# A change to a kernel

A Trainium2 kernel in raw Bass for eight cores. Each change is traced through the code before it is run; then its result is given, and at the end why.

## The inputs

From the reference program:

~~~python
kernel_name = 'mk_decoder_postln_d2_seqx_r8_5637a0'
~~~

The reference program's inputs, by name, type and shape, before any split over the cores:

~~~text
x: float32 [32, 64, 128]
ctx_1024: float32 [32, 64, 128]
mask_BxS2_bf1: bool [32, 64]
L0_attn_Wq: float32 [128, 128]
L0_attn_bq: float32 [128]
L0_attn_Wk: float32 [128, 128]
L0_attn_bk: float32 [128]
L0_attn_Wv: float32 [128, 128]
L0_attn_bv: float32 [128]
L0_xattn_Wq: float32 [128, 128]
L0_xattn_bq: float32 [128]
L0_xattn_Wk: float32 [128, 128]
L0_xattn_bk: float32 [128]
L0_xattn_Wv: float32 [128, 128]
L0_xattn_bv: float32 [128]
L0_xattn_Wo: float32 [128, 128]
L0_xattn_bo: float32 [128]
L0_ffn_Wq: float32 [128, 128]
L0_ffn_bq: float32 [128]
L0_ffn_Wk: float32 [128, 128]
L0_ffn_bk: float32 [128]
L0_ffn_Wv: float32 [128, 128]
L0_ffn_bv: float32 [128]
L0_ffn_Wo: float32 [128, 128]
L0_ffn_bo: float32 [128]
L0_ffn_Wg: float32 [128, 8]
L0_ffn_bg: float32 [8]
L0_ffn_W1: float32 [8, 128, 512]
L0_ffn_b1: float32 [8, 512]
L0_ffn_W2: float32 [8, 512, 128]
L0_ffn_b2: float32 [8, 128]
L1_attn_w_qkv: float32 [128, 384]
L1_attn_b_qkv: float32 [384]
L1_attn_w_out: float32 [128, 128]
L1_attn_b_out: float32 [128]
L1_xattn_Wq: float32 [128, 128]
L1_xattn_bq: float32 [128]
L1_xattn_Wk: float32 [128, 128]
L1_xattn_bk: float32 [128]
L1_xattn_Wv: float32 [128, 128]
L1_xattn_bv: float32 [128]
L1_xattn_Wo: float32 [128, 128]
L1_xattn_bo: float32 [128]
L1_xattn_g0: float32 [128]
L1_xattn_b0: float32 [128]
L1_xattn_g1: float32 [128]
L1_xattn_b1: float32 [128]
L1_ffn_router_w: float32 [8, 128]
L1_ffn_w_gate: float32 [8, 256, 128]
L1_ffn_w_up: float32 [8, 256, 128]
L1_ffn_w_down: float32 [8, 128, 256]
~~~

## The kernel

This version passes the check below. Parts that the changes do not touch are left out, as marked.

~~~python
from contextlib import ExitStack
import concourse.bass as bass
from concourse import mybir
F32 = mybir.dt.float32
F16 = mybir.dt.float16
BF16 = mybir.dt.bfloat16
U8 = mybir.dt.uint8
ALU = mybir.AluOpType
ACT = mybir.ActivationFunctionType
AX = mybir.AxisListType.X
P = 128
D = 128
SEQ = 64
BATCH = 32
CORES = 8
CORE_SEQS = BATCH // CORES
TOKENS = CORE_SEQS * SEQ
TILES = TOKENS // P
PAIR = P // SEQ
HEADS = 16
HD = D // HEADS
GROUPS = 4
GH = HEADS // GROUPS
HALF = HEADS // 2 * SEQ
VW = HD + 1
E = 8
D0 = 512 // P
F1 = 256 // P
INNER = (D0, F1)
BANK = 512
RING = 4
HIDDEN = 6
BIASES, BIASED = 8, 3
LAG = 4
EPS = 1e-5
MHA_SCALE = float(HD) ** -0.5
ONE_SCALE = float(D) ** -0.5
ROPE_SCALE = 0.125
MASKED = -1e8
ATT = [["0q", "0k", "0v", "row 0v"],
# ... lines 41 to 44 left out
def att_width(name):
    return E if "gate" in name else D
W_OF = {}
W_PARTS = [0]
for part in ATT:
    at = W_PARTS[-1]
# ... lines 51 to 54 left out
W_ATT = W_PARTS[-1]
# ... lines 56 to 60 left out
W_MIX = W_DN1 + E * F1 * D
LOAD, PART = 2048, 512
COLS = ["0q", "0k", "0q partner", "0k partner", "m0k", "m2k", "m0q", "1q", "1k", "m1q", "m1k", "m2q", "m0v", "m1v"]
C_OF = {name: n for n, name in enumerate(COLS)}
C_B1 = len(COLS)
N_COLS = C_B1 + E * D0
K_ID, K_ROPE, K_BLOCK, K_GROUP = 0, P, P + SEQ, P + SEQ + GH
K_SIGN = K_GROUP + GROUPS
K_IOTA = K_SIGN + 1
K_ROPE_Q = K_IOTA + E
N_CONST = K_ROPE_Q + SEQ
H_X, H_CONST = 0, TOKENS
H_COLS = H_CONST + N_CONST
N_HEAD = H_COLS + N_COLS
CLOCK = {"start": (5, 0), "x0T": (1, 1), "v0": (2, 2), "o0": (1, 1), "v2ctx": (3, 3), "xT": (1, 1), "q": (1, 1), "m0.o": (0, 2),
# ... lines 76 to 78 left out
    def __init__(self, sem, steps, inc=1):
        self.sem, self.steps, self.inc, self.given = sem, list(steps), inc, 0
        self.value = {x: (n + 1) * inc for n, x in enumerate(self.steps)}
        assert len(self.value) == len(self.steps)
    def after(self, step):
        return self.sem, self.value[step]
    def done(self, step):
        assert self.steps[self.given] == step, (self.steps[self.given], step)
        self.given += 1
        return self.sem, self.inc
def tensor_steps():
    first = ["x0T", "qk0", "v0", "ctxT", "s0", "kctx", "pT0", "o0", "v2ctx"]
    heads = {m: [f"m{m}.xT", f"m{m}.q", f"m{m}.s0", f"m{m}.s1", f"m{m}.pT0", f"m{m}.pT1", f"m{m}.o", f"m{m}.oT", f"m{m}.w"]
             for m in range(3)}
    heads[1].insert(2, "m1.kv")
    heads[2].insert(2, "m2.qt")
    second = ["x2T", "qk1", "v1", "s1", "pT1", "o1", "w1", "zT", "g0", "gT", "gb"]
    return first + heads[0] + second + heads[1] + heads[2] + ["x6T", "g1"]
def q_by_scalar(m, i):
    return m == 1 or i == 1
def pt1_by_scalar(m, i):
    return m == 2 or i == 0
def scalar_steps(i):
    first = ["x0T", "ctxT", "p0", "k2", "pT0"]
    heads = {m: [f"m{m}.xT"] + [f"m{m}.q"] * q_by_scalar(m, i) + [f"m{m}.p0"] + ([f"m{m}.p1", f"m{m}.pt0"] if i else [f"m{m}.pt0", f"m{m}.p1"]) + [f"m{m}.pt1"] * pt1_by_scalar(m, i)
             + [f"m{m}.oT"] for m in range(3)}
    norm = {n: [f"{n}.ln", f"{n}.rstd"] for n in ("l0", "l1", "l2", "l3")}
    second = ["x2T", "q1", "p1", "pT1", "o1", "zT", "z16", "g0", "gT"]
    return (first + norm["l0"] + heads[0] + norm["l1"] + second + norm["l2"] + heads[1] + norm["l3"] + heads[2]
            + ["gelu", "x16", "x6T"])
def vector_steps(i):
    def norm(n, pool=False, affine=False):
        return [f"{n}.stats", f"{n}.var"] + [f"{n}.ve"] * pool + [f"{n}.a"] * affine + [n]
    first = ["q0", "k0", "v0", "nm0", "k0ctx", "vctx", "rec0", "y0"]
    heads = {m: [f"m{m}.q"] * (not q_by_scalar(m, i)) + ["m1.kbd", "m1.v"] * (m == 1) + ["m2.qt"] * (m == 2)
             + [f"m{m}.mx0", f"m{m}.sc0", f"m{m}.mx1", f"m{m}.sc1"] + [f"m{m}.pt1"] * (not pt1_by_scalar(m, i))
             + [f"m{m}.den", f"m{m}.o"] + ["m2.oq"] * (m == 2) for m in range(3)}
    second = ["k1", "v1", "xb", "nm1", "rec1", "z", "z16", "gnm", "grec", "gates0", "yx", "yb"]
    return (first + norm("l0") + ["v2ctx"] + heads[0] + norm("l1") + second + norm("l2") + heads[1] + norm("l3")
            + heads[2] + norm("la", True, True) + ["m2.shift", "m2.y"] + norm("lb", True, True) + norm("l4", True)
            + ["x16"] + norm("l5", True))
def pool_steps():
    return ["k0", "k2", "la", "lb", "l4", "l5"]
def build(nc, t):
    ctx = ExitStack()
    with ctx:
        def sb(name, shape, dt=F32):
            return ctx.enter_context(nc.sbuf_tensor(name, shape, dt))
        def sem(name):
            return ctx.enter_context(nc.semaphore(name))
        watt = sb("watt", [P, W_ATT])
        wmix32 = sb("wmix32", [P, W_MIX])
        wmix = sb("wmix", [P, 2, W_MIX], F16)
        head = sb("head", [P, N_HEAD])
        b2 = sb("b2", [E, D])
        rot = sb("rot", [P, 2 * D])
        first_row = sb("first_row", [P, P])
        first_row16 = sb("first_row16", [P, SEQ], BF16)
        eps = sb("eps", [P, 1])
        half = sb("half", [P, 1])
        idle = sb("idle", [P, BANK], F16)
        kmask8 = sb("kmask8", [P, TOKENS], U8)
        kmask = sb("kmask", [P, TILES, P])
        ctx_low = sb("ctx_low", [P, TILES, P])
        seq_any = sb("seq_any", [P, TILES * PAIR])
        amask = sb("amask", [P, TILES, P], BF16)
        cs = sb("cs", [P, TILES, D])
        ys = sb("ys", [P, TILES, D])
        zs = sb("zs", [P, TILES, D])
        xT = sb("xT", [P, TILES, P])
        ctxT = sb("ctxT", [P, TILES, P])
# ... lines 150 to 152 left out
        qz = sb("qz", [P, TILES, GROUPS, P])
        kT = sb("kT", [P, TILES, P])
        kbd = [sb(f"kbd{m}", [P, TILES, GH, P]) for m in range(3)]
        vpad = [sb(f"vpad{m}", [P, TILES, PAIR, HEADS // 2, 2, VW]) for m in range(3)]
        v1 = sb("v1", [SEQ, TILES, PAIR, D])
        probs = sb("probs", [P, TILES, 2, HALF])
        pt = sb("pt", [P, TILES, 2, HALF])
        p1 = sb("p1", [P, TILES, SEQ])
        p1T = sb("p1T", [SEQ, TILES, P])
        oT = sb("oT", [P, TILES, P])
        os_ = sb("os", [P, TILES, HEADS, HD])
        qt = sb("qt", [P, TILES, D])
        mx = sb("mx", [P, TILES, 2, HEADS // 2])
        rden = sb("rden", [P, TILES, HEADS])
        sm = sb("sm", [P, TILES, 4])
        stats = sb("stats", [P, TILES, 6])
        mv = sb("mv", [P, TILES, 2])
        ve = sb("ve", [P, TILES, 1])
        rstd = sb("rstd", [P, TILES, 1])
        ge = sb("ge", [P, TILES, E])
        gates = sb("gates", [P, 2, TILES, E])
        gatesT = sb("gatesT", [E, TILES, P])
        gw = sb("gw", [P, 12, TILES, E])
        gm = sb("gm", [P, 8, TILES])
        x16 = sb("x16", [P, 2, 2, TOKENS], F16)
        h32 = sb("h32", [P, HIDDEN, TOKENS])
        h16 = sb("h16", [P, HIDDEN, 2, TOKENS], F16)
        banks = {x: [ctx.enter_context(nc.psum_tensor(f"bank_{x}{i}", [P, BANK], F32)) for i in range(TILES)] for x in "abcx"}
# ... lines 181 to 187 left out
        filled, rotated, masked, idle_filled = sem("filled"), sem("rotated"), sem("masked"), sem("idle_filled")
        wmix_lo = Signal(sem("wmix_lo"), parts)
        pe_did = [Signal(sem(f"tensor_did{i}"), tensor_steps()) for i in range(TILES)]
        act_did = [Signal(sem(f"scalar_did{i}"), scalar_steps(i)) for i in range(TILES)]
        dve_did = [Signal(sem(f"vector_did{i}"), vector_steps(i)) for i in range(TILES)]
# ... lines 193 to 210 left out
        def h32_after(c):
            return (h32_by_vector if c in h32_by_vector.value else h32_by_scalar).after(c)
        def lo_after(c):
            return (lo_by_v if c in lo_by_v.value else lo_by_pool).after(c)
        def used_after(c):
            f, n = c
            return h_used.after(c) if c in h_used.value else y_full.after((f, n // INNER[f]))
        def lockstep(chain):
            live = [chain(i) for i in range(TILES)]
            while live:
                live = [c for c in live if next(c, "ended") != "ended"]
        xs = head[:, H_X:H_X + TOKENS].rearrange("p (t d) -> p t d", t=TILES)
        kc = head[:, H_CONST:H_CONST + N_CONST]
        cols = head[:, H_COLS:H_COLS + N_COLS]
        def weight(name):
            return watt[:, W_OF[name]:W_OF[name] + att_width(name)]
        def parity(ap, u):
            return ap.rearrange("p (j u i) -> p u j i", u=2, i=HD)[:, u]
        def row(name):
            return weight("row " + name)
        def col(name):
            return cols[:, C_OF[name]:C_OF[name] + 1]
        def at_bank(x, i, a=0, n=P):
            return banks[x][i][:, a:a + n]
        def scores(i, hb):
            return banks["ab"[hb]][i][:].rearrange("p (h k) -> p h k", k=SEQ)
        def attended(i):
            return at_bank("b", i, 0, HEADS * VW).rearrange("p (h w) -> p h w", h=HEADS)
        def up_bank(n):
            return banks["ab"[n % 2]][n % RING // 2]
        def y_bank(e):
            return banks["x"][e % 2][:, 0:TOKENS]
        def by_seq(ap):
            return ap.rearrange("p (s k) -> p s k", s=PAIR)
        def blocks(ap):
            return ap.unsqueeze(1).broadcast_to([P, GH, P])
        block_mask = kc[:, K_BLOCK:K_BLOCK + GH].unsqueeze(2).broadcast_to([P, GH, P])
        group_mask = kc[:, K_GROUP:K_GROUP + GROUPS].unsqueeze(2).broadcast_to([P, GROUPS, P])
        @block.sync
# ... lines 250 to 264 left out
        def _(pe):
            mm = nc.tensor.matmul
            def transpose(out, src, n=P):
                return nc.tensor.transpose(out, src, kc[0:n, K_ID:K_ID + n])
            def prod3(out, left, right, first=True, last=True, check=False):
                mm(out, left(0), right(0), start=first, stop=False, skip_group_check=check)
                mm(out, left(0), right(1), start=False, stop=False, skip_group_check=check)
                return mm(out, left(1), right(0), start=False, stop=last, skip_group_check=check)
            def keep_clock(step, i, x="a"):
                for _ in range(CLOCK[step][i]):
                    mm(banks[x][i][:], idle[:, 0:P], idle[:], start=True, stop=True)
            def project(out, name, src):
                return mm(out, weight(name), src, start=True, stop=True)
            def with_bias(out, name):
                mm(out, first_row[:], row(name), start=True, stop=False)
            def project_tokens(out, src, name):
                return mm(out, src, weight(name), start=True, stop=True)
            def values_of(out, name, src):
                for b in range(PAIR):
                    for u in range(2):
                        last = mm(out[64 * u:64 * u + 64, b * 64:(b + 1) * 64], src[:, b * SEQ:(b + 1) * SEQ], parity(weight(name), u),
                                  start=True, stop=True)
                return last
            def single(i, a):
                pe.wait_ge(*act_did[i].after("x2T" if a else "x0T"))
                if a == 0:
                    pe.wait_ge(rotated, 1)
                for n, (x, at) in enumerate((("x", P), ("c", 0))):
                    last = mm(at_bank(x, i, at), weight(f"1{'qk'[n]}") if a else rot[:, n * D:(n + 1) * D], xT[:, i], start=True, stop=True)
                last.then_inc(*pe_did[i].done(f"qk{a}"))
                for b in range(PAIR):
                    last = mm(at_bank("a", i, b * D)[0:SEQ], xT[:, i, b * SEQ:(b + 1) * SEQ], weight(f"{a}v"), start=True, stop=True)
                last.then_inc(*pe_did[i].done(f"v{a}"))
                if a == 0:
                    pe.wait_ge(ctx_in, 16)
                    transpose(at_bank("b", i), cs[:, i]).then_inc(*pe_did[i].done("ctxT"))
                yield
                if a:
                    pe.wait_ge(*act_did[i].after("q1"))
                pe.wait_ge(*dve_did[i].after(f"k{a}"))
                for b in range(PAIR):
                    at = slice(b * SEQ, (b + 1) * SEQ)
                    last = mm(at_bank("x", i, 3 * P, SEQ)[at], qT[:, i, at], kT[:, i, at], start=True, stop=True)
                last.then_inc(*pe_did[i].done(f"s{a}"))
                if a == 0:
                    pe.wait_ge(*act_did[i].after("ctxT"))
                    pe.wait_ge(watt_in[1], 16)
                    project(at_bank("b", i, P), "m0k", ctxT[:, i])
                    values_of(at_bank("b", i, 2 * P), "m0v", ctxT[:, i])
                    project(at_bank("c", i, P), "m2k", ctxT[:, i]).then_inc(*pe_did[i].done("kctx"))
                yield
                pe.wait_ge(*dve_did[i].after(f"v{a}"))
                keep_clock(f"v{a}", i)
                pe.wait_ge(*act_did[i].after(f"p{a}"))
                transpose(at_bank("a", i, 2 * P)[0:SEQ], p1[:, i]).then_inc(*pe_did[i].done(f"pT{a}"))
                yield
                pe.wait_ge(*act_did[i].after(f"pT{a}"))
                for b in range(PAIR):
                    at = slice(b * SEQ, (b + 1) * SEQ)
                    if a:
                        last = mm(at_bank("x", i)[:, at], v1[:, i, b], p1T[:, i, at], start=True, stop=True)
                    else:
                        last = mm(at_bank("x", i)[at], p1T[:, i, at], v1[:, i, b], start=True, stop=True)
                last.then_inc(*pe_did[i].done(f"o{a}"))
                keep_clock(f"o{a}", i)
                yield
                if a == 0:
                    pe.wait_ge(*act_did[i].after("k2"))
                    values_of(at_bank("c", i, 2 * P), "m2v", k2T[:, i]).then_inc(*pe_did[i].done("v2ctx"))
                    keep_clock("v2ctx", i)
                else:
                    pe.wait_ge(*act_did[i].after("o1"))
                    project_tokens(at_bank("c", i), oT[:, i], "1o").then_inc(*pe_did[i].done("w1"))
                    keep_clock("w1", i)
                yield
            def mha(i, m, normed):
                pe.wait_ge(*dve_did[i].after(normed))
                transpose(at_bank("x", i), xs[:, i]).then_inc(*pe_did[i].done(f"m{m}.xT"))
                keep_clock("xT", i)
                yield
                pe.wait_ge(*act_did[i].after(f"m{m}.xT"))
                project(at_bank("x", i, P), f"m{m}q", xT[:, i]).then_inc(*pe_did[i].done(f"m{m}.q"))
                if m == 1:
                    project(at_bank("c", i), "m1k", xT[:, i])
                    values_of(at_bank("c", i, P), "m1v", xT[:, i]).then_inc(*pe_did[i].done("m1.kv"))
                if m == 2:
                    mm(at_bank("c", i), xT[:, i], weight("m2q"), start=True, stop=True).then_inc(*pe_did[i].done("m2.qt"))
                keep_clock("q", i)
                if m == 0:
                    pe.wait_ge(masked, 4)
                    pe.wait_ge(*dve_did[i].after("vctx"))
                    for hb in range(2):
                        for b in range(PAIR):
                            at = slice(b * SEQ, (b + 1) * SEQ)
                            mm(banks["ab"[hb]][i][at, :], first_row16[:], amask[:, i, at].unsqueeze(1).broadcast_to([P, HEADS // 2, SEQ]),
                               start=True, stop=False, skip_group_check=True)
                yield
                pe.wait_ge(*(act_did if q_by_scalar(m, i) else dve_did)[i].after(f"m{m}.q"))
                pe.wait_ge(*(dve_did[i].after("m1.kbd") if m == 1 else pool_did[i].after(f"k{m}")))
                for g in range(GROUPS):
                    for b in range(PAIR):
                        at = slice(b * SEQ, (b + 1) * SEQ)
                        out = at_bank("ab"[g // 2], i, g % 2 * 256, 256)[at]
                        last = mm(out, qz[:, i, g, at], kbd[m][:, i, :, at], start=m > 0, stop=m > 0 or g % 2 == 1, skip_group_check=m == 0)
                    if g % 2:
                        last.then_inc(*pe_did[i].done(f"m{m}.s{g // 2}"))
                yield
                def transposed(hb):
                    pe.wait_ge(*act_did[i].after(f"m{m}.p{hb}"))
                    for j in range(4):
                        last = transpose(at_bank("ca"[hb], i, j * P), probs[:, i, hb, j * P:(j + 1) * P])
                    last.then_inc(*pe_did[i].done(f"m{m}.pT{hb}"))
                def attend(hb):
                    pe.wait_ge(*(dve_did if hb and not pt1_by_scalar(m, i) else act_did)[i].after(f"m{m}.pt{hb}"))
                    for j in range(4):
                        for b in range(PAIR):
                            last = mm(at_bank("b", i, (4 * hb + j) * 2 * VW, 2 * VW)[64 * b:64 * b + 64], pt[:, i, hb, j * P + b * SEQ:j * P + (b + 1) * SEQ],
                                      vpad[m][:, i, b, 4 * hb + j].rearrange("p u w -> p (u w)"), start=True, stop=True)
                    if hb == 1:
                        last.then_inc(*pe_did[i].done(f"m{m}.o"))
                        keep_clock(f"m{m}.o", i)
                transposed(0)
                if i == 0:
                    keep_clock("s", i, "x")
                    for j in range(TILES):
                        with_bias(at_bank("x", j, 2 * P), f"m{m}o")
                        if m < 2:
                            mm(at_bank("x", j, 2 * P), xT[:, j], kc[:, K_ID:K_ID + P], start=False, stop=False)
                else:
                    yield
                transposed(1)
                yield
                attend(0)
                keep_clock("att0", i, "c")
                if i == 0:
                    yield
                attend(1)
                yield
                pe.wait_ge(*dve_did[i].after("la" if m == 2 else f"m{m}.o"))
                transpose(at_bank("c", i), zs[:, i] if m == 2 else os_[:, i].rearrange("p h d -> p (h d)")).then_inc(*pe_did[i].done(f"m{m}.oT"))
                keep_clock("oT", i)
                if m < 2:
                    yield
                pe.wait_ge(*act_did[i].after(f"m{m}.oT"))
                mm(at_bank("x", i, 2 * P), oT[:, i], weight(f"m{m}o"), start=False, stop=True).then_inc(*pe_did[i].done(f"m{m}.w"))
                keep_clock(f"m{m}.w", i)
                yield
            def before_mixture0(i):
                if i == 0:
                    pe.wait_ge(idle_filled, 1)
                    keep_clock("start", i)
                pe.wait_ge(head_in, 16)
                transpose(at_bank("x", i), xs[:, i]).then_inc(*pe_did[i].done("x0T"))
                keep_clock("x0T", i)
                pe.wait_ge(watt_in[0], 16)
                yield
                yield from single(i, 0)
                pe.wait_ge(filled, 3)
                pe.wait_ge(watt_in[2], 16)
                yield from mha(i, 0, "l0")
                pe.wait_ge(*dve_did[i].after("l1"))
                transpose(at_bank("x", i), xs[:, i]).then_inc(*pe_did[i].done("x2T"))
                keep_clock("xT", i)
                yield
                yield from single(i, 1)
                pe.wait_ge(*dve_did[i].after("z"))
                transpose(at_bank("x", i), zs[:, i]).then_inc(*pe_did[i].done("zT"))
                keep_clock("zT", i)
                yield
                pe.wait_ge(*act_did[i].after("zT"))
                with_bias(at_bank("c", i, P, E), "gate")
                mm(at_bank("c", i, P, E), xT[:, i], weight("gate 0"), start=False, stop=True).then_inc(*pe_did[i].done("g0"))
                yield
            def gate_biases(i):
                pe.wait_ge(*dve_did[i].after("gates0"))
                transpose(at_bank("c", i, 3 * P)[0:E], gates[:, 0, i]).then_inc(*pe_did[i].done("gT"))
                yield
            def add_gate_biases(i):
                pe.wait_ge(*act_did[i].after("gT"))
                pe.wait_ge(b2_in, 16)
                mm(at_bank("c", i), gatesT[:, i], b2[:], start=True, stop=True).then_inc(*pe_did[i].done("gb"))
                yield
            def before_mixture1(i):
# ... lines 448 to 458 left out
            def gate_scores(i):
                pe.wait_ge(*act_did[i].after("x6T"))
                mm(at_bank("c", i, P, E), xT[:, i], weight("gate 1"), start=True, stop=True).then_inc(*pe_did[i].done("g1"))
                yield
            def mixture(f):
# ... lines 464 to 510 left out
        def _(act):
            go = nc.scalar.activation
            def copied(i, step, dst, src):
                act.wait_ge(*pe_did[i].after(step))
                go(dst, src, ACT.Copy).then_inc(*act_did[i].done(step))
            def norm(i, name):
                act.wait_ge(*dve_did[i].after(f"{name}.var"))
                go(ve[:, i], mv[:, i, 1:2], ACT.Ln, bias=eps[:]).then_inc(*act_did[i].done(f"{name}.ln"))
                act.wait_ge(*act_did[i].after(f"{name}.ln"))
                go(rstd[:, i], ve[:, i], ACT.Exp, scale=-0.5).then_inc(*act_did[i].done(f"{name}.rstd"))
                yield
            def softmax(i, a):
                act.wait_ge(*dve_did[i].after(f"nm{a}"))
                go(p1[:, i], at_bank("x", i, 3 * P, SEQ), ACT.Exp, bias=sm[:, i, 1:2],
                   accum_out=sm[:, i, 2:3]).then_inc(*act_did[i].done(f"p{a}"))
                yield
                if a == 0:
                    act.wait_ge(*pe_did[i].after("kctx"))
                    go(k2T[:, i], at_bank("c", i, P), ACT.Identity, bias=col("m2k")).then_inc(*act_did[i].done("k2"))
                copied(i, f"pT{a}", p1T[:, i], at_bank("a", i, 2 * P)[0:SEQ])
                yield
            def mha(i, m):
                copied(i, f"m{m}.xT", xT[:, i], at_bank("x", i))
                yield
                if q_by_scalar(m, i):
                    act.wait_ge(*pe_did[i].after(f"m{m}.q"))
                    for g in range(GROUPS):
                        at = slice(32 * g, 32 * g + 32)
                        last = go(qz[at, i, g], at_bank("x", i, P)[at], ACT.Identity, bias=col(f"m{m}q")[at])
                    last.then_inc(*act_did[i].done(f"m{m}.q"))
                yield
                def exp(hb):
                    act.wait_ge(*dve_did[i].after(f"m{m}.sc{hb}"))
                    go(probs[:, i, hb], probs[:, i, hb], ACT.Exp, scale=MHA_SCALE).then_inc(*act_did[i].done(f"m{m}.p{hb}"))
                exp(0)
                if i:
                    exp(1)
                    yield
                act.wait_ge(*pe_did[i].after(f"m{m}.pT0"))
                go(pt[:, i, 0], banks["c"][i][:], ACT.Copy).then_inc(*act_did[i].done(f"m{m}.pt0"))
                if i == 0:
                    exp(1)
                yield
                if pt1_by_scalar(m, i):
                    act.wait_ge(*pe_did[i].after(f"m{m}.pT1"))
                    go(pt[:, i, 1], banks["a"][i][:], ACT.Copy).then_inc(*act_did[i].done(f"m{m}.pt1"))
                    if m == 2 and i == TILES - 1:
                        nc.scalar.preload_act_table_set("gelu_and_others")
                    yield
                if m == 2 and i == 0:
                    yield
                if m < 2:
                    act.wait_ge(*pe_did[i].after(f"m{m}.oT"))
                    go(oT[:, i], at_bank("c", i), ACT.Identity, bias=col(f"m{m}v")).then_inc(*act_did[i].done(f"m{m}.oT"))
                    yield
                else:
                    copied(i, f"m{m}.oT", oT[:, i], at_bank("c", i))
            def before_mixture0(i):
                copied(i, "x0T", xT[:, i], at_bank("x", i))
                yield
                copied(i, "ctxT", ctxT[:, i], at_bank("b", i))
                yield
                yield from softmax(i, 0)
                act.wait_ge(filled, 3)
                yield from norm(i, "l0")
                yield from mha(i, 0)
                yield from norm(i, "l1")
                copied(i, "x2T", xT[:, i], at_bank("x", i))
                yield
                act.wait_ge(*pe_did[i].after("qk1"))
                act.wait_ge(rotated, 3)
                go(qT[:, i], at_bank("x", i, P), ACT.Identity, bias=col("1q"), scale=ONE_SCALE).then_inc(*act_did[i].done("q1"))
                yield
                yield from softmax(i, 1)
                copied(i, "o1", oT[:, i], at_bank("x", i))
                yield
                copied(i, "zT", xT[:, i], at_bank("x", i))
                go(x16[:, 0, 0, i * P:(i + 1) * P], at_bank("x", i), ACT.Copy).then_inc(*act_did[i].done("z16"))
                yield
                act.wait_ge(*dve_did[i].after("gnm"))
                go(ge[:, i], at_bank("c", i, P, E), ACT.Exp, bias=sm[:, i, 1:2], accum_out=sm[:, i, 2:3]).then_inc(*act_did[i].done("g0"))
                yield
            def gate_biases(i):
                copied(i, "gT", gatesT[:, i], at_bank("c", i, 3 * P)[0:E])
                yield
            def before_mixture1(i):
# ... lines 597 to 599 left out
                yield from mha(i, 2)
                act.wait_ge(*pe_did[i].after("m2.w"))
                go(ys[:, i], at_bank("x", i, 2 * P), ACT.Gelu).then_inc(*act_did[i].done("gelu"))
                if i == TILES - 1:
                    nc.scalar.preload_act_table_set("silu_and_others")
                yield
                act.wait_ge(*pe_did[i].after("x6T"))
                go(x16[:, 1, 0, i * P:(i + 1) * P], at_bank("x", i), ACT.Copy).then_inc(*act_did[i].done("x16"))
                yield
                act.wait_ge(*dve_did[i].after("x16"))
                copied(i, "x6T", xT[:, i], at_bank("x", i))
                yield
            def mixture0():
                for n in range(E * D0):
                    c = (0, n)
                    bias = cols[:, C_B1 + n:C_B1 + n + 1]
                    act.wait_ge(*up_full.after(c))
                    if n >= HIDDEN:
                        act.wait_ge(*used_after((0, n - HIDDEN)))
                    go(h16[:, n % HIDDEN, 0], up_bank(n)[:, 0:TOKENS], ACT.Relu, bias=bias).then_inc(*hi_done.done(c))
                    if c in h32_by_scalar.value:
                        if n >= HIDDEN:
                            act.wait_ge(*lo_after((0, n - HIDDEN)))
                        go(h32[:, n % HIDDEN], up_bank(n)[:, 0:TOKENS], ACT.Relu, bias=bias).then_inc(*h32_by_scalar.done(c))
                    if n == BIASES:
                        lockstep(gate_biases)
            def mixture1():
                for n in range(E * F1 + 1):
                    if n < E * F1:
                        c = (1, n)
                        act.wait_ge(*up_full.after(c))
                        if n >= HIDDEN:
                            act.wait_ge(*lo_after((1, n - HIDDEN)))
                        go(h32[:, n % HIDDEN], up_bank(n)[:, 0:TOKENS], ACT.Silu).then_inc(*silu_done.done(c))
                    if n == 3:
                        act.wait_ge(*gate_link.after(12))
# ... lines 636 to 642 left out
            def weights(n):
                at = slice(W_PARTS[n], W_PARTS[n + 1])
                act.dma_start(watt[:, at], t["watt"][:, at]).then_inc(watt_in[n], 16)
# ... lines 646 to 656 left out
        def _(dve):
            v = nc.vector
            tt, stt = v.tensor_tensor, v.scalar_tensor_tensor
            def norm_stats(i, name, src):
                v.bn_stats(stats[:, i], src).then_inc(*dve_did[i].done(f"{name}.stats"))
                dve.wait_ge(*dve_did[i].after(f"{name}.stats"))
                v.bn_aggr(mv[:, i], stats[:, i]).then_inc(*dve_did[i].done(f"{name}.var"))
            def norm(i, name, src, pool=False, gain=None, shift=None, dst=None):
                dst = xs[:, i] if dst is None else dst
                norm_stats(i, name, src)
                if pool:
                    dve.wait_ge(*dve_did[i].after(f"{name}.var"))
                    v.tensor_scalar(ve[:, i], mv[:, i, 1:2], EPS, None, ALU.add).then_inc(*dve_did[i].done(f"{name}.ve"))
                if gain is not None:
                    dve.wait_ge(*dve_did[i].after(f"{name}.var"))
                    stt(zs[:, i], src, mv[:, i, 0:1], gain, ALU.subtract, ALU.mult).then_inc(*dve_did[i].done(f"{name}.a"))
                yield
                dve.wait_ge(*(pool_did[i].after(name) if pool else act_did[i].after(f"{name}.rstd")))
                if gain is None:
                    last = v.tensor_scalar(dst, src, mv[:, i, 0:1], rstd[:, i], ALU.subtract, ALU.mult)
                else:
                    dve.wait_ge(*dve_did[i].after(f"{name}.a"))
                    last = stt(dst, zs[:, i], rstd[:, i], shift, ALU.mult, ALU.add)
                last.then_inc(*dve_did[i].done(name))
                yield
            def place_values(i, m, src, step):
                for u in range(2):
                    at = slice(64 * u, 64 * u + 64)
                    last = v.tensor_copy(vpad[m][at, i, :, :, u, 0:HD], src[at].rearrange("p (b j d) -> p b j d", b=PAIR, d=HD))
                last.then_inc(*dve_did[i].done(step))
            def single(i, a):
                dve.wait_ge(*pe_did[i].after(f"qk{a}"))
                if a == 0:
                    for n, (x, dst) in enumerate((("q", qT), ("k", kT))):
                        rope = kc[:, (K_ROPE_Q, K_ROPE)[n]:(K_ROPE_Q, K_ROPE)[n] + SEQ].unsqueeze(1).broadcast_to([P, PAIR, SEQ])
                        stt(by_seq(dst[:, i]), by_seq(at_bank("xc"[n], i, (P, 0)[n])), col(f"0{x}"), rope, ALU.add, ALU.mult).then_inc(*dve_did[i].done(f"{x}0"))
                else:
                    v.tensor_scalar(kT[:, i], at_bank("c", i), col("1k"), None, ALU.add).then_inc(*dve_did[i].done("k1"))
                dve.wait_ge(*pe_did[i].after(f"v{a}"))
                tt(v1[:, i], at_bank("a", i, 0, PAIR * D)[0:SEQ].rearrange("p (b d) -> p b d", b=PAIR), row(f"{a}v")[0:SEQ].unsqueeze(1).broadcast_to([SEQ, PAIR, D]),
                   ALU.add).then_inc(*dve_did[i].done(f"v{a}"))
                if a:
                    tt(zs[:, i], xs[:, i], row("1o"), ALU.add).then_inc(*dve_did[i].done("xb"))
                yield
                dve.wait_ge(*pe_did[i].after(f"s{a}"))
                v.reduce_max(sm[:, i, 1:2], at_bank("x", i, 3 * P, SEQ), AX, negate=True).then_inc(*dve_did[i].done(f"nm{a}"))
                yield
                if a == 0:
                    if i == 0:
                        mask()
                    yield from context(i)
                dve.wait_ge(*act_did[i].after(f"p{a}"))
                v.reciprocal(sm[:, i, 3:4], sm[:, i, 2:3]).then_inc(*dve_did[i].done(f"rec{a}"))
                dve.wait_ge(*dve_did[i].after(f"rec{a}"))
                yield
            def mask():
                seqs = (lambda ap: ap.rearrange("p t (s k) -> p (t s) k", s=PAIR))
                dve.wait_ge(mask_in, 16)
                v.tensor_copy(kmask[:].rearrange("p t k -> p (t k)"), kmask8[:]).then_inc(masked, 1)
                dve.wait_ge(masked, 1)
                v.reduce_max(seq_any[:], seqs(kmask[:]), AX).then_inc(masked, 1)
                dve.wait_ge(masked, 2)
                tt(seqs(ctx_low[:]), seqs(kmask[:]), seq_any[:].unsqueeze(2).broadcast_to([P, TILES * PAIR, SEQ]), ALU.subtract).then_inc(masked, 1)
                dve.wait_ge(masked, 3)
                v.tensor_scalar(amask[:], ctx_low[:], -MASKED / MHA_SCALE, None, ALU.mult).then_inc(masked, 1)
            def context(i):
                dve.wait_ge(masked, 4)
                dve.wait_ge(*pe_did[i].after("kctx"))
                stt(k0T[:, i], at_bank("b", i, P), col("m0k"), kmask[:, i], ALU.add, ALU.mult).then_inc(*dve_did[i].done("k0ctx"))
                dve.wait_ge(filled, 3)
                place_values(i, 0, at_bank("b", i, 2 * P), "vctx")
                yield
            def mha(i, m):
                if not q_by_scalar(m, i):
                    dve.wait_ge(*pe_did[i].after(f"m{m}.q"))
                    stt(qz[:, i], blocks(at_bank("x", i, P)), col(f"m{m}q"), group_mask, ALU.add, ALU.mult).then_inc(*dve_did[i].done(f"m{m}.q"))
                if m == 1:
                    dve.wait_ge(*pe_did[i].after("m1.kv"))
                    stt(kbd[1][:, i], blocks(at_bank("c", i)), col("m1k"), block_mask, ALU.add, ALU.mult).then_inc(*dve_did[i].done("m1.kbd"))
                    place_values(i, 1, at_bank("c", i, P), "m1.v")
                if m == 2:
                    dve.wait_ge(*pe_did[i].after("m2.qt"))
                    dve.wait_ge(rotated, 4)
                    tt(qt[:, i], at_bank("c", i), row("m2q"), ALU.add).then_inc(*dve_did[i].done("m2.qt"))
                yield
                for hb in range(2):
                    dve.wait_ge(*pe_did[i].after(f"m{m}.s{hb}"))
                    v.reduce_max(mx[:, i, hb], scores(i, hb), AX).then_inc(*dve_did[i].done(f"m{m}.mx{hb}"))
                    dve.wait_ge(*dve_did[i].after(f"m{m}.mx{hb}"))
                    tt(probs[:, i, hb].rearrange("p (h k) -> p h k", k=SEQ), scores(i, hb),
                       mx[:, i, hb].unsqueeze(2).broadcast_to([P, HEADS // 2, SEQ]), ALU.subtract).then_inc(*dve_did[i].done(f"m{m}.sc{hb}"))
                yield
                if not pt1_by_scalar(m, i):
                    dve.wait_ge(*pe_did[i].after(f"m{m}.pT1"))
                    v.tensor_copy(pt[:, i, 1], banks["a"][i][:]).then_inc(*dve_did[i].done(f"m{m}.pt1"))
                if i or m < 2:
                    yield
                dve.wait_ge(*pe_did[i].after(f"m{m}.o"))
                v.reciprocal(rden[:, i], attended(i)[:, :, HD]).then_inc(*dve_did[i].done(f"m{m}.den"))
                dve.wait_ge(*dve_did[i].after(f"m{m}.den"))
                tt(os_[:, i], attended(i)[:, :, 0:HD], rden[:, i].unsqueeze(2).broadcast_to([P, HEADS, HD]), ALU.mult).then_inc(*dve_did[i].done(f"m{m}.o"))
                yield
            def residual(i, m, name):
                dve.wait_ge(*pe_did[i].after(f"m{m}.w"))
                yield from norm(i, name, at_bank("x", i, 2 * P))
            def before_mixture0(i):
                yield from single(i, 0)
                dve.wait_ge(*pe_did[i].after("o0"))
                stt(at_bank("x", i, 2 * P), at_bank("x", i), sm[:, i, 3:4], xs[:, i], ALU.mult, ALU.add).then_inc(*dve_did[i].done("y0"))
# ... lines 766 to 777 left out
                at = slice(i * P, (i + 1) * P)
                tt(x16[:, 0, 1, at], at_bank("x", i), x16[:, 0, 0, at], ALU.subtract).then_inc(*dve_did[i].done("z16"))
                yield
                dve.wait_ge(*pe_did[i].after("g0"))
                v.reduce_max(sm[:, i, 1:2], at_bank("c", i, P, E), AX, negate=True).then_inc(*dve_did[i].done("gnm"))
                yield
            def gates0(i):
                dve.wait_ge(*act_did[i].after("g0"))
                v.reciprocal(sm[:, i, 3:4], sm[:, i, 2:3]).then_inc(*dve_did[i].done("grec"))
                dve.wait_ge(*dve_did[i].after("grec"))
                v.tensor_scalar(gates[:, 0, i], ge[:, i], sm[:, i, 3:4], None, ALU.mult).then_inc(*dve_did[i].done("gates0"))
                yield
            def residuals(i):
                tt(ys[:, i], zs[:, i], xs[:, i], ALU.add).then_inc(*dve_did[i].done("yx"))
                yield
            def add_biases(i):
                dve.wait_ge(*pe_did[i].after("gb"))
                dve.wait_ge(*y_read.after((0, BIASED - 1)))
                tt(ys[:, i], ys[:, i], at_bank("c", i), ALU.add).then_inc(*dve_did[i].done("yb"))
                yield
            def weigh(f, e):
# ... lines 799 to 840 left out
                def spread(ap):
                    return ap.unsqueeze(2).broadcast_to([P, TILES, E])
                def first_of(vals, top, c, onehot, n):
                    tt(onehot, vals, spread(top), ALU.is_equal).then_inc(*gate_link.done(n))
                    dve.wait_ge(*gate_link.after(n))
                    stt(tmp, onehot, -float(E), iota, ALU.mult, ALU.add).then_inc(*gate_link.done(n + 1))
                    dve.wait_ge(*gate_link.after(n + 1))
                    yield
                    v.tensor_reduce(c, tmp, AX, ALU.min).then_inc(*gate_link.done(n + 2))
                    dve.wait_ge(*gate_link.after(n + 2))
                    tt(onehot, tmp, spread(c), ALU.is_equal).then_inc(*gate_link.done(n + 3))
                    dve.wait_ge(*gate_link.after(n + 3))
                    yield
# ... lines 854 to 915 left out
            def before_mixture1(i):
# ... lines 917 to 925 left out
                dve.wait_ge(*dve_did[i].after("m2.o"))
                tt(flat, flat, qt[:, i], ALU.add).then_inc(*dve_did[i].done("m2.oq"))
                dve.wait_ge(*dve_did[i].after("m2.oq"))
                yield from norm(i, "la", flat, pool=True, gain=row("g0"), shift=row("b0"), dst=zs[:, i])
                if i == 0:
                    yield
                tt(cs[:, i], xs[:, i], row("b1"), ALU.add).then_inc(*dve_did[i].done("m2.shift"))
                dve.wait_ge(*act_did[i].after("gelu"))
                tt(ys[:, i], ys[:, i], zs[:, i], ALU.add).then_inc(*dve_did[i].done("m2.y"))
                dve.wait_ge(*dve_did[i].after("m2.y"))
                yield from norm(i, "lb", ys[:, i], pool=True, gain=row("g1"), shift=cs[:, i], dst=ys[:, i])
# ... lines 937 to 939 left out
                at = slice(i * P, (i + 1) * P)
                tt(x16[:, 1, 1, at], at_bank("x", i), x16[:, 1, 0, at], ALU.subtract).then_inc(*dve_did[i].done("x16"))
                yield
            def leave(i):
                dve.wait_ge(*y_read.after((1, E - 1)))
                yield from norm(i, "l5", ys[:, i], pool=True)
# ... lines 946 to 950 left out
            tt(new[:, 0], old[:, 0], old[:, 1], ALU.subtract)
            tt(new[:, 1], old[:, 1], old[:, 0], ALU.add).then_inc(rotated, 1)
            stt(cols[:, at:at + 2], cols[:, partner:partner + 2], kc[:, K_SIGN:K_SIGN + 1], cols[:, at:at + 2], ALU.mult, ALU.add).then_inc(rotated, 1)
            v.tensor_scalar(col("1q"), col("1q"), ONE_SCALE, None, ALU.mult).then_inc(rotated, 1)
            dve.wait_ge(rotated, 3)
# ... lines 956 to 962 left out
        def _(pool):
            g = nc.gpsimd
            def split(n):
                at = slice(n * PART, (n + 1) * PART)
                pool.wait_ge(wmix32_in[n * PART // LOAD], 16)
                pool.wait_ge(wmix_hi_in[n * PART // LOAD], 16)
                g.tensor_tensor(wmix[:, 1, at], wmix32[:, at], wmix[:, 0, at], ALU.subtract).then_inc(*wmix_lo.done(n))
            def key_blocks(i, m):
                pool.wait_ge(*(act_did[i].after("k2") if m else dve_did[i].after("k0ctx")))
                g.tensor_tensor(kbd[m][:, i], blocks((k2T if m else k0T)[:, i]), block_mask, ALU.mult).then_inc(*pool_did[i].done(f"k{m}"))
            def power(i, name):
                pool.wait_ge(*dve_did[i].after(f"{name}.ve"))
                g.tensor_tensor(rstd[:, i], ve[:, i], half[:], ALU.pow).then_inc(*pool_did[i].done(name))
            def lo(f, n):
                c = (f, n)
                pool.wait_ge(*hi_done.after(c))
                pool.wait_ge(*h32_after(c))
                g.tensor_tensor(h16[:, n % HIDDEN, 1], h32[:, n % HIDDEN], h16[:, n % HIDDEN, 0], ALU.subtract).then_inc(*lo_by_pool.done(c))
            def load_hi(n):
                pool.dma_start(wmix[:, 0, n * LOAD:(n + 1) * LOAD], t["wmix"][:, n * LOAD:(n + 1) * LOAD]).then_inc(wmix_hi_in[n], 16)
# ... lines 983 to 987 left out
            g.memset(first_row[:], 0.0)
            g.memset(first_row16[:], 0.0).then_inc(filled, 1)
            pool.wait_ge(filled, 1)
            for u in range(2):
                for m in range(3):
                    last = g.memset(vpad[m][64 * u:64 * u + 64, :, :, :, u, HD], 1.0)
                if u:
                    g.memset(first_row[0:1, :], 1.0)
                    last = g.memset(first_row16[0:1, :], 1.0)
                last.then_inc(filled, 1)
                pool.wait_ge(filled, u + 2)
            pool.wait_ge(head_in, 16)
            pool.wait_ge(watt_in[2], 16)
            first = W_GA1 // LOAD
            for n in loads[:first]:
                load_hi(n)
            for i in range(TILES):
                key_blocks(i, 0)
            for n in loads[first:]:
                load_hi(n)
            early = W_GA1 // PART
            for n in parts[:early]:
                split(n)
            for n in range(E * D0):
                if (0, n) in lo_by_pool.value:
# ... lines 1013 to 1045 left out
    def att(name):
        return np.broadcast_to(bias[name[4:]][None], (P, att_width(name))) if name.startswith("row ") else proj[name]
# ... lines 1048 to 1071 left out
    def by_tile(a):
        return a.reshape(TILES, P, D).transpose(1, 0, 2).reshape(P, TOKENS)
# ... lines 1074 to 1079 left out
def kernel(**inputs):
    import numpy as np
    import concourse.bacc as bacc
    from concourse.bass_utils import run_bass_kernel_spmd
    nc = bacc.Bacc("TRN2", target_bir_lowering=False, num_devices=CORES)
    cores = [{"in_" + name: np.ascontiguousarray(a) for name, a in core.items()} for core in _arrays(inputs)]
    t = {name[3:]: nc.dram_tensor(name, a.shape, mybir.dt.from_np(a.dtype), kind="ExternalInput").ap() for name, a in cores[0].items()}
    t["out"] = nc.dram_tensor("out", (TOKENS, D), F32, kind="ExternalOutput").ap()
    build(nc, t)
    r = run_bass_kernel_spmd(nc, cores, core_ids=list(range(CORES)))
    return np.concatenate([core["out"].reshape(CORE_SEQS, SEQ, D) for core in r.results], axis=0)
~~~

## The check

Each version is built for the chip and then run in the instruction-level simulator with its race detector on. The run must end, and the outputs must be finite and agree with the reference within bounds. A version can fail by a data race, a semaphore race, a deadlock, NaN or inf, wrong values, a read of memory that it has not written, or a refusal by the build. The simulator fills memory that was never written with NaN and refuses most reads of bytes that still belong to an earlier tile.

## Change 1, to the kernel above

~~~diff
--- before.py
+++ after.py
@@ -88,7 +88,7 @@
         return self.sem, self.inc
 def tensor_steps():
     first = ["x0T", "qk0", "v0", "ctxT", "s0", "kctx", "pT0", "o0", "v2ctx"]
-    heads = {m: [f"m{m}.xT", f"m{m}.q", f"m{m}.s0", f"m{m}.s1", f"m{m}.pT0", f"m{m}.pT1", f"m{m}.o", f"m{m}.oT", f"m{m}.w"]
+    heads = {m: [f"m{m}.xT", f"m{m}.q", f"m{m}.s0", f"m{m}.s1", f"m{m}.sc0", f"m{m}.sc1", f"m{m}.pT0", f"m{m}.pT1", f"m{m}.o", f"m{m}.oT", f"m{m}.w"]
              for m in range(3)}
     heads[1].insert(2, "m1.kv")
     heads[2].insert(2, "m2.qt")
@@ -111,7 +111,7 @@
         return [f"{n}.stats", f"{n}.var"] + [f"{n}.ve"] * pool + [f"{n}.a"] * affine + [n]
     first = ["q0", "k0", "v0", "nm0", "k0ctx", "vctx", "rec0", "y0"]
     heads = {m: [f"m{m}.q"] * (not q_by_scalar(m, i)) + ["m1.kbd", "m1.v"] * (m == 1) + ["m2.qt"] * (m == 2)
-             + [f"m{m}.mx0", f"m{m}.sc0", f"m{m}.mx1", f"m{m}.sc1"] + [f"m{m}.pt1"] * (not pt1_by_scalar(m, i))
+             + [f"m{m}.mx0", f"m{m}.lo0", f"m{m}.mx1", f"m{m}.lo1"] + [f"m{m}.pt1"] * (not pt1_by_scalar(m, i))
              + [f"m{m}.den", f"m{m}.o"] + ["m2.oq"] * (m == 2) for m in range(3)}
     second = ["k1", "v1", "xb", "nm1", "rec1", "z", "z16", "gnm", "grec", "gates0", "yx", "yb"]
     return (first + norm("l0") + ["v2ctx"] + heads[0] + norm("l1") + second + norm("l2") + heads[1] + norm("l3")
@@ -134,6 +134,7 @@
         rot = sb("rot", [P, 2 * D])
         first_row = sb("first_row", [P, P])
         first_row16 = sb("first_row16", [P, SEQ], BF16)
+        ident16 = sb("ident16", [P, P], BF16)
         eps = sb("eps", [P, 1])
         half = sb("half", [P, 1])
         idle = sb("idle", [P, BANK], F16)
@@ -163,6 +164,7 @@
         os_ = sb("os", [P, TILES, HEADS, HD])
         qt = sb("qt", [P, TILES, D])
         mx = sb("mx", [P, TILES, 2, HEADS // 2])
+        mx_lo = sb("mx_lo", [P, TILES, 2, HEADS // 2], BF16)
         rden = sb("rden", [P, TILES, HEADS])
         sm = sb("sm", [P, TILES, 4])
         stats = sb("stats", [P, TILES, 6])
@@ -234,6 +236,8 @@
             return banks[x][i][:, a:a + n]
         def scores(i, hb):
             return banks["ab"[hb]][i][:].rearrange("p (h k) -> p h k", k=SEQ)
+        def mx_hi(i, hb):
+            return mx[:, i, hb].bitcast(BF16).rearrange("p (h two) -> p two h", two=2)[:, 1]
         def attended(i):
             return at_bank("b", i, 0, HEADS * VW).rearrange("p (h w) -> p h w", h=HEADS)
         def up_bank(n):
@@ -361,13 +365,28 @@
                 yield
                 pe.wait_ge(*(act_did if q_by_scalar(m, i) else dve_did)[i].after(f"m{m}.q"))
                 pe.wait_ge(*(dve_did[i].after("m1.kbd") if m == 1 else pool_did[i].after(f"k{m}")))
+                def lowered(hb):
+                    dve_step = dve_did[i].after
+                    pe.wait_ge(*dve_step(f"m{m}.mx{hb}"))
+                    mm(banks["ab"[hb]][i][:], ident16[:], mx_hi(i, hb).unsqueeze(2).broadcast_to([P, HEADS // 2, SEQ]),
+                       start=False, stop=False, skip_group_check=True)
+                    pe.wait_ge(*dve_step(f"m{m}.lo{hb}"))
+                    mm(banks["ab"[hb]][i][:], ident16[:], mx_lo[:, i, hb].unsqueeze(2).broadcast_to([P, HEADS // 2, SEQ]),
+                       start=False, stop=True, skip_group_check=True).then_inc(*pe_did[i].done(f"m{m}.sc{hb}"))
                 for g in range(GROUPS):
                     for b in range(PAIR):
                         at = slice(b * SEQ, (b + 1) * SEQ)
                         out = at_bank("ab"[g // 2], i, g % 2 * 256, 256)[at]
-                        last = mm(out, qz[:, i, g, at], kbd[m][:, i, :, at], start=m > 0, stop=m > 0 or g % 2 == 1, skip_group_check=m == 0)
+                        last = mm(out, qz[:, i, g, at], kbd[m][:, i, :, at], start=m > 0 and g % 2 == 0, stop=False, skip_group_check=True)
                     if g % 2:
                         last.then_inc(*pe_did[i].done(f"m{m}.s{g // 2}"))
+                        if i == 1 and g == 1:
+                            yield
+                yield
+                lowered(0)
+                if i:
+                    yield
+                lowered(1)
                 yield
                 def transposed(hb):
                     pe.wait_ge(*act_did[i].after(f"m{m}.p{hb}"))
@@ -419,7 +438,7 @@
                 pe.wait_ge(watt_in[0], 16)
                 yield
                 yield from single(i, 0)
-                pe.wait_ge(filled, 3)
+                pe.wait_ge(filled, 4)
                 pe.wait_ge(watt_in[2], 16)
                 yield from mha(i, 0, "l0")
                 pe.wait_ge(*dve_did[i].after("l1"))
@@ -540,8 +559,8 @@
                     last.then_inc(*act_did[i].done(f"m{m}.q"))
                 yield
                 def exp(hb):
-                    act.wait_ge(*dve_did[i].after(f"m{m}.sc{hb}"))
-                    go(probs[:, i, hb], probs[:, i, hb], ACT.Exp, scale=MHA_SCALE).then_inc(*act_did[i].done(f"m{m}.p{hb}"))
+                    act.wait_ge(*pe_did[i].after(f"m{m}.sc{hb}"))
+                    go(probs[:, i, hb], banks["ab"[hb]][i][:], ACT.Exp, scale=MHA_SCALE).then_inc(*act_did[i].done(f"m{m}.p{hb}"))
                 exp(0)
                 if i:
                     exp(1)
@@ -741,10 +760,9 @@
                 yield
                 for hb in range(2):
                     dve.wait_ge(*pe_did[i].after(f"m{m}.s{hb}"))
-                    v.reduce_max(mx[:, i, hb], scores(i, hb), AX).then_inc(*dve_did[i].done(f"m{m}.mx{hb}"))
+                    v.reduce_max(mx[:, i, hb], scores(i, hb), AX, negate=True).then_inc(*dve_did[i].done(f"m{m}.mx{hb}"))
                     dve.wait_ge(*dve_did[i].after(f"m{m}.mx{hb}"))
-                    tt(probs[:, i, hb].rearrange("p (h k) -> p h k", k=SEQ), scores(i, hb),
-                       mx[:, i, hb].unsqueeze(2).broadcast_to([P, HEADS // 2, SEQ]), ALU.subtract).then_inc(*dve_did[i].done(f"m{m}.sc{hb}"))
+                    tt(mx_lo[:, i, hb], mx[:, i, hb], mx_hi(i, hb), ALU.subtract).then_inc(*dve_did[i].done(f"m{m}.lo{hb}"))
                 yield
                 if not pt1_by_scalar(m, i):
                     dve.wait_ge(*pe_did[i].after(f"m{m}.pT1"))
@@ -997,6 +1015,7 @@
                 last.then_inc(filled, 1)
                 pool.wait_ge(filled, u + 2)
             pool.wait_ge(head_in, 16)
+            g.tensor_copy(ident16[:], kc[:, K_ID:K_ID + P]).then_inc(filled, 1)
             pool.wait_ge(watt_in[2], 16)
             first = W_GA1 // LOAD
             for n in loads[:first]:
~~~

### Trace

1. The hunks in order.
 - `tensor_steps`: `m.sc0`, `m.sc1` join after `m.s1` on `pe_did`.
 - `vector_steps`: `sc0/sc1` become `lo0/lo1` on `dve_did`.
 - New SBUF: `ident16` [128,128] BF16 and `mx_lo` [128,2,2,8] BF16.
 - `mx_hi`: a view of the upper BF16 halves of `mx`.
 - PE `mha`: `lowered(hb)` adds two matmuls into bank a or b. Score flags change to `start=m > 0 and g % 2 == 0, stop=False`, and yields are added.
 - PE `before_mixture0`: `filled` 3 becomes 4.
 - ACT `exp`: waits on `pe_did`, reads the PSUM bank.
 - DVE: negated max, then `mx_lo`, in place of the `probs` write.
 - Pool: `ident16` copy, incrementing `filled`.

2. Do the step lists match the `done` calls? The PE issues s0 (g=1), s1 (g=3), sc0, sc1, pT0, pT1, as listed. `heads[1].insert(2, ...)` and `heads[2].insert(2, ...)` still land after `m.q`. DVE issues mx0, lo0, mx1, lo1, as listed. The one printed user of `sc{hb}` is `exp`, now looking in `act.wait_ge(*pe_did[i].after(f"m{m}.sc{hb}"))`. No name is missing in the printed lines.

3. Who writes `ident16` before the PE reads it? Pool has `pool.wait_ge(head_in, 16)` and then the copy of `kc[:, K_ID:K_ID + P]` with an increment. `filled` goes 1, then 2 (u=0), then 3 (u=1), and Pool waits for 3 before the copy makes it 4. Those increments are ordered. ACT and DVE wait for 3, which only the earlier increments can reach. The PE waits for 4 before `mha(i, 0)`, so the bytes are ready. SBUF to SBUF on Pool with a cast of 0 and 1 is exact.

4. Do the accumulation bits give scores plus shift? For m=0 the mask matmul has `start=True` over all 512 columns of each 64-partition half; the scores then add. For m=1, g=0 starts and clears the 2 KiB bank over its two quadrants, writing columns 0 to 255. g=1 without start finds clear bits in columns 256 to 511 and overwrites, as the Trainium skill's PSUM page describes. g=2 and g=3 do the same in bank b. The b=0 and b=1 halves are different quadrants. `lowered` then adds where all bits are set. Could `keep_clock` clear bank a in between? Its "q" call precedes the scores and "s" uses x; each call writes its own tile's bank. The sums hold.

5. Is the shift accurate? `mx_hi` is the truncated upper half of an fp32 word and `mx_lo` the BF16 remainder. The same shift enters every key of a head, so numerator and denominator share any small error. The identity product reproduces each row's value. DVE waits on `mx{hb}` before `mx_lo` reads it, and the PE waits on `mx` and `lo` separately.

6. Can bank accesses collide? DVE reads bank a after s0, while the PE may write bank b for s1. `lowered(0)` waits for mx0 before writing a. `exp(1)` now reads bank b, which `attend(0)` overwrites after only `pt0`; on tile 0 ACT issues `pt0` before `exp(1)`. But `transposed(1)`, with its wait on `p1`, stands before `attend(0)` on the PE. `transposed(1)` overwrites bank a only after p0 and p1. Ordered.

7. How do the new yields move the PE queue? `before_mixture0` is printed in full for the PE, and its yields before `mha` are equal for both tiles, so both enter together. By round, for m=0:
 - R1: xT for both. R2: q and mask for both.
 - R3: tile 0 s0 and s1; tile 1 s0, then `if i == 1 and g == 1: yield`.
 - R4: tile 0 `lowered(0)` and `lowered(1)`; tile 1 s1.
 - R5: tile 0 `transposed(0)` and `transposed(1)`; tile 1 `lowered(0)`.
 - R6: tile 0 `attend(0)`; tile 1 `lowered(1)`.
 - R7: tile 0 `attend(1)`; tile 1 `transposed(0)`.
 - R8: tile 0 waits on DVE `m0.o`, then oT; tile 1 `transposed(1)`, giving `m0.pT1`.
 Tile 1 gained three yields and tile 0 one. Before the change tile 1's `transposed(1)` came in round 5, ahead of tile 0's wait on `m0.o` in round 7.

8. Does ACT keep up through R7? Tile 0: exp(0) after sc0 (R4), pt0 after pT0 (R5), exp(1). Tile 1: exp(0) after R5, exp(1) after R6. Then tile 0's pt1, which lets R7's `attend(1)` go, and tile 1's pt0 after R7. ACT next waits for tile 0's oT from R8. No cycle arises among PE and ACT up to there.

9. In which order does DVE serve the two tiles? Its `mha` segments are: q; both mx/lo pairs; `pt1` if not by scalar; den and o. `pt1_by_scalar(0, i)` is true for tile 0 and false for tile 1. At m=0 the line `if i or m < 2: yield` makes both tiles yield after the `pt1` segment. In lockstep that gives: tile 0 mx/lo, tile 1 mx/lo, tile 0 nothing, tile 1 `dve.wait_ge(*pe_did[i].after(f"m{m}.pT1"))`, and only then tile 0's `den` and `m0.o`. The mx/lo round completes: tile 1's s1 (R4) needs only tile 0's lo steps, already issued.

10. Does that close a cycle? DVE stands at tile 1's wait for `m0.pT1`, with tile 0's `m0.o` behind it in its stream. The PE stands in R8 at tile 0's `pe.wait_ge(*dve_did[i].after("la" if m == 2 else f"m{m}.o"))`, with tile 1's `transposed(1)` behind it. Neither stream can pass its own wait, and no other engine increments either step. The cycle is independent of timing.

11. What rests on unseen lines? Part of DVE's `before_mixture0` between `y0` and the norm work is left out, so an unequal yield there cannot be excluded. The printed DVE `single`, `context` and `norm` yield equally for both tiles. Tile 0's otherwise empty yield at m<2 also fits placing tile 1's `pt1` ahead of tile 0's `o`.

12. Weighing: names, bits, precision, `filled` and bank order all hold. The fault met first is the PE–DVE wait cycle in m=0, certain on every schedule if the DVE tiles enter `mha` together. The forecast is a deadlock.

Verdict before the run: it deadlocks (chance of passing: 17 in 100).

### Result

The version deadlocked.

~~~text
DeadlockException: Deadlock detected!
simulate(): machine quiescent with 62 timeline(s) still parked — deadlock:
  core 0 I-1463: parked on SemWait { wait: SyncWait { sync_type: semaphore, id: 128, ant_name: Some("tensor_did0"), wait_mode: sem_ge_imm, wait_value: Some(19), wait_reg: None }, receive_overhead_ns: 8 }
  core 0 I-1899: parked on SemWait { wait: SyncWait { sync_type: semaphore, id: 129, ant_name: Some("tensor_did1"), wait_mode: sem_ge_imm, wait_value: Some(17), wait_reg: None }, receive_overhead_ns: 7 }
[cut]
~~~

## Trying a fix

Step 10 found it: tensor_did0 at 19 is `m0.oT` on tile 0, and tensor_did1 at 17 is `m0.pT1` on tile 1. The message is cut. The two tile-1 yields must go, so that `transposed(1)` again precedes tile 0's `m0.o` wait and the tiles stay aligned.

~~~diff
--- before.py
+++ after.py
@@ -381,10 +381,6 @@
                     if g % 2:
                         last.then_inc(*pe_did[i].done(f"m{m}.s{g // 2}"))
-                        if i == 1 and g == 1:
-                            yield
                 yield
                 lowered(0)
-                if i:
-                    yield
                 lowered(1)
                 yield
~~~

Both tiles now gain one round, so tile 1's `transposed(1)` is issued in round 6 and tile 0's `m0.o` wait in round 8. Both tiles' `lowered` calls need only maxima whose scores were issued a round earlier. The same holds for m=1 and m=2. The remaining risks are a fault hidden so far, such as precision or the accumulation of the BF16 shift, and left-out code that counts rounds; both look small. Chance of passing: 84 in 100.

The patched version passed the check.

The run confirms that the version ends and passes with both yields gone; it was not run on a chip. This cures the cycle. For the cycle at m=0 alone, "The two tile-1 yields must go" asks for more than is needed: with either one removed, `transposed(1)` falls in round 7, ahead of the `m0.o` wait in round 8. Removing only one was not run, and it leaves tile 1 a round late, so `attend(1)` on tile 1 falls in round 8, behind tile 0's wait. At m=2 that wait is for `la`, which DVE issues behind tile 1's wait for `m2.o` if its tiles enter `mha` together; lines left out there decide this. Tile 1's scores and `lowered` calls are no longer spread over extra rounds.

## Why change 1 failed

The deciding rule comes from the code: an engine's stream cannot pass its own unmet wait, so two in-order streams that each hold the step the other needs never move. Both waits stood in the original kernel. Tile 1's `transposed(1)` in round 5, ahead of tile 0's wait in round 7, kept them apart. A chip would hang too: the Trainium skill's hang page lists unsatisfiable semaphore waits as a cause.

The trace in hindsight. The forecast was right. Steps 7, 9 and 10 decided it: the round count, the DVE segment order and the wait cycle.

Step 11 rested on left-out lines, the unseen part of DVE's `before_mixture0`. The DVE wait shown in the message fits the equal entry assumed there, and so does the patched version, which passed with only PE yields removed.

The accumulation flags, the split shift and the `filled` count of steps 3 to 5 stand unchanged in the patched version, so the check accepts them. They were not run on a chip. The trace named no second fault, and the run shows none.

To carry over. When yields are added to one engine's lockstep chains, recount the rounds for each tile, and check that every step another engine awaits for one tile is issued before this engine's wait on work queued behind that engine's wait.
